# A change to a kernel

A Trainium2 kernel in raw Bass. Each change is traced through the code before it is run; then its result is given, and at the end why.

## The inputs

From the reference program:

~~~python
kernel_name = 'mk_hybrid_d2_jaxref_r8_948e2f'
~~~

The reference program's inputs, by name, type and shape:

~~~text
L0_attn_a_x: float32 [2, 1024, 128]
L0_attn_a_query_proj: float32 [16, 64, 128]
L0_attn_a_key_proj: float32 [128, 64]
L0_attn_a_value_proj: float32 [128, 64]
L0_attn_a_output_proj: float32 [128, 16, 64]
L0_attn_b_w_q: float32 [16, 64, 128]
L0_attn_b_w_k: float32 [16, 64, 128]
L0_attn_b_w_v: float32 [16, 64, 128]
L0_attn_b_w_o: float32 [128, 1024]
L0_ffn_weight: float32 [128, 128]
L0_ffn_bias: float32 [128]
L1_attn_a_Wq: float32 [128, 16, 64]
L1_attn_a_Wkv_down: float32 [128, 32]
L1_attn_a_Wk_up: float32 [32, 16, 64]
L1_attn_a_Wv_up: float32 [32, 16, 64]
L1_attn_a_Wout: float32 [16, 64, 128]
L1_attn_b_Q_w: float32 [16, 128, 64]
L1_attn_b_Q_b: float32 [16, 64]
L1_attn_b_K_w: float32 [16, 128, 64]
L1_attn_b_K_b: float32 [16, 64]
L1_attn_b_V_w: float32 [16, 128, 64]
L1_attn_b_V_b: float32 [16, 64]
L1_attn_b_O_w: float32 [16, 64, 128]
L1_attn_b_O_b: float32 [128]
L1_ffn_router: float32 [128, 8]
L1_ffn_experts_gate: float32 [8, 128, 64]
L1_ffn_experts_up: float32 [8, 128, 64]
L1_ffn_experts_down: float32 [8, 64, 128]
L1_ffn_shared_gate: float32 [128, 128]
L1_ffn_shared_up: float32 [128, 128]
L1_ffn_shared_down: float32 [128, 128]
~~~

## The kernel

This version passes the check below. Parts that the changes do not touch are left out, as marked.

~~~python
import numpy as np
import concourse.bass as bass
from concourse import mybir
from contextlib import ExitStack, contextmanager
F32 = mybir.dt.float32
F32R = mybir.dt.float32r
I32 = mybir.dt.int32
BF16 = mybir.dt.bfloat16
ALU = mybir.AluOpType
ACT = mybir.ActivationFunctionType
AX = mybir.AxisListType
B, S, D = 2, 1024, 128
T = B * S
P = 128
TILES = T // P
BANK = 512
GROUPS = T // BANK
TPG = BANK // P
H, HD = 16, 64
PAIRS = H // 2
# ... lines 21 to 23 left out
QB = 32
# ... lines 25 to 27 left out
EPS = 1e-5
# ... lines 29 to 32 left out
QUARTERS = 4
# ... lines 34 to 39 left out
        def sem(name):
            semaphores.append(nc.alloc_semaphore(name=name))
            return semaphores[-1]
# ... lines 43 to 45 left out
def chain(engine, sem):
    count = [0]
    def link(ins, behind=0):
        count[0] += 1
        ins.then_inc(sem, 1)
        if count[0] > behind:
            engine.wait_ge(sem, count[0] - behind)
    def settle():
        engine.wait_ge(sem, count[0])
    link.settle = settle
    return link
def setup_phase(nc, m, a, dram):
    with phase(nc) as (ctx, sem):
# ... lines 59 to 65 left out
        at, latent_weights = 2048, []
        for width in (D, LATENT, LATENT, D):
# ... lines 68 to 129 left out
        def _(dve):
            link = chain(dve, vchain)
# ... lines 132 to 161 left out
def quant_buffers(nc, ctx, m, tag, at, blocks):
    width = blocks * QB
    return ([m.scratch[:, at + 2 * n * width:at + 2 * (n + 1) * width].rearrange("p (h c) -> p h c", h=2)
             for n in range(4)],
            [ctx.enter_context(nc.sbuf_tensor(f"scale{n}_{tag}", [P, 2, blocks], F32)) for n in range(2)])
def quantise(nc, link, buffers, parts, blocks, ready):
# ... lines 168 to 171 left out
    def steps(part):
        src, out, half = part
        (y, power, z, up), (scale, inverse) = ([b[:, half, :] for b in some] for some in buffers)
        def wide(a):
            return a.unsqueeze(2).to_broadcast([P, blocks, QB])
        return (lambda: v.tensor_reduce(scale, split(src), AX.X, ALU.max, apply_absolute_value=True),
                lambda: v.tensor_scalar(scale, scale, 1.0 / FP6_MAX, 1e-30, ALU.mult, ALU.max),
                lambda: v.reciprocal(inverse, scale),
                lambda: v.tensor_tensor(split(y), split(src), wide(inverse), ALU.mult),
                lambda: v.tensor_scalar(power.bitcast(I32), y.bitcast(I32), 0x7F800000, None, ALU.bitwise_and),
                lambda: v.tensor_scalar(power, power, 1.0, None, ALU.max),
                lambda: v.scalar_tensor_tensor(z, power, big, y, ALU.mult, ALU.add),
                lambda: v.scalar_tensor_tensor(z, power, -big, z, ALU.mult, ALU.add),
                lambda: v.tensor_tensor(y, z, y, ALU.subtract),
                lambda: v.scalar_tensor_tensor(up, power, 1 / 16, y, ALU.mult, ALU.is_le),
                lambda: v.tensor_tensor(up, up, power, ALU.mult),
                lambda: v.scalar_tensor_tensor(z, up, -1 / 8, z, ALU.mult, ALU.add),
                lambda: v.tensor_tensor(split(out), split(z), wide(scale), ALU.mult))
    *most, last = zip(*(steps(part) for part in parts))
    for step in most:
        for one in step:
            link(one(), behind=len(parts) - 1)
# ... lines 194 to 200 stand in the diff
        var_ready, std_ready, shift_ready, turned = (sem(n) for n in ("var_ready", "std_ready", "shift_ready", "turned"))
        normed = [sem("normed_scalar"), sem("normed_vector")]
        vchain, quantised, copied, product = sem("vchain"), sem("quantised"), sem("copied"), sem("product")
        stats = ctx.enter_context(nc.sbuf_tensor(f"stats_{tag}", [P, TILES, 6], F32))
        mv = ctx.enter_context(nc.sbuf_tensor(f"mv_{tag}", [P, TILES, 2], F32))
        var, rstd, shift = (ctx.enter_context(nc.sbuf_tensor(f"{name}_{tag}", [P, TILES], F32))
                            for name in ("var", "rstd", "shift"))
        xn = m.scratch[:, 0:T].rearrange("p (t d) -> p t d", d=D)
# ... lines 209 to 215 stand in the diff
                for t in range(TPG):
# ... lines 217 to 257 stand in the diff
                    last = nc.vector.tensor_scalar(xn[:, t, :], m.x[:, t, :], mv[:, t, 0:1], rstd[:, t:t + 1],
                                                   ALU.subtract, ALU.mult)
# ... lines 260 to 266 stand in the diff
                    flat = [m.scratch[:, i * BANK:(i + 1) * BANK] for i in (g, g + 1)]
# ... lines 268 to 290 stand in the diff
    "a0": dict(q="wq0", k="wk0", v="wv0", o="wo0"),
    "a1": dict(q="wq1", k="wk1", v="wv1", o="wo1"),
    "a2": dict(q="wq_latent", k="kv_down4", v="kv_down2", o="wo_latent"),
# ... lines 294 to 305 left out
def attention_phase(nc, m, a, tag, dram, after, causal, biased=False, shared=False):
    with phase(nc) as (ctx, new_sem):
        def sem(name):
            return new_sem(f"{name}_{tag}")
        next_in, bias_scaled = sem("next_in"), sem("bias_scaled")
        bias_mm, bias_out = sem("bias_mm"), sem("bias_out")
        small_mm, small_out = sem("small_mm"), sem("small_out")
        rounded = sem("rounded")
# ... lines 314 to 320 stand in the diff
        HEADS = (slice(0, HD), slice(HD, P))
        SCALE = HD ** -0.5
        ITEMS = PAIRS * B
# ... lines 324 to 343 left out
        def unit(i, s):
            return 2 * i + s
# ... lines 346 to 359 left out
        use_of = {(kind, i, part): n for n, (_, kind, i, part) in enumerate(uses)}
        uses_at = {}
        for n, (g, kind, i, part) in enumerate(uses):
# ... lines 363 to 389 left out
        def _(pe):
            def scores(g):
# ... lines 392 to 394 left out
                if g == first_step(i, s):
                    pe.wait_ge(small_out, use_of["top", i, s] + 1)
                out, width = score[g % 2], BANK - lo
# ... lines 398 to 431 left out
            def mix_step(g):
                i, s, k, lo = step(g)
                pe.wait_ge(exped, g + 1)
                if k == 0:
                    pe.wait_ge(mixed_out, unit(i, s))
                if k == 0 and s == 0 and (not shared or i < B):
                    pe.wait_ge(small_out, use_of["v", i, 0 if shared else 1] + 1)
# ... lines 439 to 444 left out
            def use_small(n, kind, i, part):
                if n >= 1:
                    pe.wait_ge(small_out, n)
# ... lines 448 to 451 left out
                elif kind == "v":
                    width = HD if shared else P
# ... lines 454 to 457 left out
                elif kind == "top":
                    pe.wait_ge(max_ready, unit(i, part) + 1)
# ... lines 460 to 465 left out
                else:
                    pe.wait_ge(normed, unit(i, part) + 1)
# ... lines 468 to 497 left out
        def _(act):
            def exps(g):
# ... lines 500 to 505 left out
                elif k == 0 and i > 0:
                    act.wait_ge(small_mm, use_of["total", i - 1, s] + 1)
                act.activation(probabilities(g)[:, :, lo:BANK], score[g % 2][:, :, 0:BANK - lo], ACT.Exp)\
                    .then_inc(exped, 1)
            def take_mixed(i, s):
                u = unit(i, s)
                act.wait_ge(weighed, end_step(i, s))
                if u >= 2:
                    act.wait_ge(normed, u - 1)
                act.activation(a.mixed_raw[:, u % 2, :], mix, ACT.Copy).then_inc(mixed_out, 1)
            def take_small(n, kind, i, part):
# ... lines 517 to 539 left out
                elif kind == "top":
                    if i >= 1:
                        act.wait_ge(scored, end_step(i - 1, part))
                    for t in range(TPG):
                        last = act.activation(a.max_row[:, part, t * P:(t + 1) * P], small[:, 0:P], ACT.Copy,
# ... lines 545 to 551 stand in the diff
                for one in (g, g + 1):
                    if 0 <= one < TOTAL:
                        exps(one)
# ... lines 555 to 566 left out
        def _(dve):
            v = nc.vector
            def row_max(c):
# ... lines 570 to 572 left out
                if split_max[s]:
                    out = a.half_max[:, part, t % TPG, :]
                    if part == 0 and t % TPG == 0 and unit(i, s) > 0:
                        dve.wait_ge(max_ready, unit(i, s))
                else:
                    out = a.neg_max[:, s, 0, t % TPG:P:HD]
                    if t % TPG == 0 and i >= 1:
                        dve.wait_ge(small_mm, use_of["top", i - 1, s] + 1)
                last = v.tensor_reduce(out, chunk_ps[:, :, 0:hi - lo], AX.X, ALU.max, negate=True)
                last.then_inc(maxed, 1)
                if c % NS == last_chunk[s]:
                    if split_max[s]:
                        if i >= 1:
                            dve.wait_ge(small_mm, use_of["top", i - 1, s] + 1)
                        dve.wait_ge(maxed, c + 1)
                        v.tensor_reduce(a.neg_max[:, s, 0, :].rearrange("p (h t) -> p t h", h=2)[:, 0:TPG, :],
                                        a.half_max[:].rearrange("p a t h -> p t h a"), AX.X, ALU.min)\
                            .then_inc(max_ready, 1)
# ... lines 591 to 607 stand in the diff
                v.tensor_tensor(a.mixed[:], a.mixed_raw[:, u % 2, :], a.inverse[:], ALU.mult).then_inc(normed, 1)
            def add_out(n, i, s):
                dve.wait_ge(small_mm, n + 1)
                at = i % B * QT + s * TPG
                x = m.x[:, at:at + TPG, :]
                v.tensor_tensor(x, x, small.rearrange("p (t d) -> p t d", d=D), ALU.add).then_inc(small_out, 1)
            if biased:
                v.tensor_scalar(a.qk_bias[:, :, 0:1], a.qk_bias[:, :, 0:1], SCALE, None, ALU.mult)\
                    .then_inc(bias_scaled, 1)
                dve.wait_ge(bias_mm, 1)
                four = [1, TPG, D]
# ... lines 619 to 638 stand in the diff
        @block.gpsimd
        def _(pool):
            def round_off(n, kind, i, part):
                pool.wait_ge(small_out, n + 1)
                if i >= 2 and not (shared and kind == "k"):
                    pool.wait_ge(chunked, (i - 1) * NS)
                cols = slice(part * BANK, (part + 1) * BANK)
                if kind == "k":
                    src, dst = a.k[:, key_slot(i, 3), cols], a.k_near[:, key_slot(i, 2), cols]
                else:
                    src, dst = a.q[:, i % 3, cols], a.q_near[:, i % 2, cols]
                pool.tensor_copy(dst, src).then_inc(rounded, 1)
            def add_up(g):
# ... lines 652 to 658 left out
                pool.tensor_tensor(sums, sums, probabilities(g)[:, :, lo:BANK], ALU.add).then_inc(summed, 1)
# ... lines 660 to 687 left out
def stream_phase(nc, m, a, dram, after):
    with phase(nc) as (ctx, new_sem):
        def sem(name):
            return new_sem(f"{name}_stream")
        next_in = sem("next_in")
        small_mm, small_out = sem("small_mm"), sem("small_out")
        rounded = sem("rounded")
# ... lines 695 to 701 stand in the diff
        chunk_ps, mix, small = m.ps[:, 4:6, :], m.ps[:, 6, :], m.ps[:, 7, :]
        HEADS = (slice(0, HD), slice(HD, P))
        SCALE = HD ** -0.5
        QT = S // P
        layers = [dict(tag="a0", causal=False, shared=True), dict(tag="a1", causal=True, shared=False)]
# ... lines 707 to 712 left out
        for n, layer in enumerate(layers):
            for b in range(B):
                for pair in range(PAIRS):
                    if pair == 0 or not layer["shared"]:
# ... lines 717 to 722 left out
        ITEMS, TOTAL = len(items), len(all_steps)
# ... lines 724 to 737 left out
        def unit(i, s):
            return 2 * i + s
# ... lines 740 to 745 left out
        def when(i):
            if layer_of(i)["causal"]:
                at = {("top", 0): -6, ("top", 1): 2, ("total", 0): 7, ("out", 0): 13, ("total", 1): 15, ("out", 1): 22,
                      ("q", 0): -15, ("q", 1): -12}
            else:
                at = {("top", 0): -2, ("top", 1): 6, ("total", 0): 11, ("out", 0): 18, ("total", 1): 19, ("out", 1): 26,
# ... lines 752 to 758 left out
        NORM_DVE = {("stats", 0): 2, ("stats", 1): 3, ("gather", 0): 5, ("invert", 0): 6, ("stats", 2): 42,
                    ("stats", 3): 44, ("gather", 1): 45, ("invert", 1): 47} | {("quantise", n): 9 + n for n in range(26)}
        NORM_ACT = {("root", 0): 5, ("even", 0): 7, ("even", 1): 8, ("root", 1): 46, ("even", 2): 48, ("even", 3): 49}
# ... lines 762 to 768 stand in the diff
        uses.sort()
        use_of = {(kind, i, part): n for n, (_, kind, i, part) in enumerate(uses)}
        uses_at, dve_at, act_at = {}, {}, {}
        for n, (g, kind, i, part) in enumerate(uses):
# ... lines 773 to 793 left out
        BT = S // P
# ... lines 795 to 797 left out
        at = 5 * S
# ... lines 799 to 801 left out
        mv = m.scratch[:, at + 6 * BT:at + 8 * BT].rearrange("p (t c) -> p t c", c=2)
        var, rstd, shift = (m.scratch[:, at + n * BT:at + (n + 1) * BT] for n in (8, 9, 10))
        block = ctx.enter_context(nc.Block())
        @block.sync
        def _(sp):
            last = owners[B - 1][-1]
            sp.wait_ge(small_mm, use_of["out", last, 1] + 1)
# ... lines 809 to 811 left out
        def _(pe):
            def scores(g):
# ... lines 814 to 816 left out
                if g == first_step(i, s):
                    pe.wait_ge(small_out, use_of["top", i, s] + 1)
                out, width = score[g % 2], BANK - lo
# ... lines 820 to 853 left out
            def mix_step(g):
                i, s, k, lo = step(g)
                pe.wait_ge(exped, g + 1)
                if k == 0:
                    pe.wait_ge(mixed_out, unit(i, s))
                    if s == 0 and starts_owner(i):
                        pe.wait_ge(small_out, use_of["v", i, 0 if layer_of(i)["shared"] else 1] + 1)
# ... lines 861 to 866 left out
            def project(kind, i, part):
                _, b, pair, _ = items[i]
# ... lines 869 to 871 left out
            def values(i, part):
                _, b, pair, _ = items[i]
                shared = layer_of(i)["shared"]
                width = HD if shared else P
# ... lines 876 to 880 left out
            def use_small(n, kind, i, part):
                if n >= 1:
                    pe.wait_ge(small_out, n)
# ... lines 884 to 887 left out
                elif kind == "top":
                    pe.wait_ge(max_ready, unit(i, part) + 1)
# ... lines 890 to 895 left out
                elif kind == "out":
                    pe.wait_ge(normed, unit(i, part) + 1)
# ... lines 898 to 900 left out
                elif kind == "turn":
                    if part < 2:
                        pe.wait_ge(quantised, 2 * i + part + 1)
# ... lines 904 to 931 left out
        def _(act):
            def exps(g):
# ... lines 934 to 939 left out
                elif k == 0 and i > 0:
                    act.wait_ge(small_mm, use_of["total", i - 1, s] + 1)
                act.activation(probabilities(g)[:, :, lo:BANK], score[g % 2][:, :, 0:BANK - lo], ACT.Exp)\
                    .then_inc(exped, 1)
            def take_mixed(i, s):
                u = unit(i, s)
                act.wait_ge(weighed, end_step(i, s))
                if u >= 2:
                    act.wait_ge(normed, u - 1)
                act.activation(a.mixed_raw[:, u % 2, :], mix, ACT.Copy).then_inc(mixed_out, 1)
            def take_small(n, kind, i, part):
# ... lines 951 to 968 left out
                elif kind == "top":
                    if i >= 1:
                        act.wait_ge(scored, end_step(i - 1, part))
                    for t in range(TPG):
                        last = act.activation(a.max_row[:, part, t * P:(t + 1) * P], small[:, 0:P], ACT.Copy,
# ... lines 974 to 980 stand in the diff
                    last = act.activation(m.xn_t[:, at:at + BANK], small, ACT.Copy)
                last.then_inc(small_out, 1)
            def root(n, part):
                act.wait_ge(var_ready, 2 * n + part + 1)
                act.activation(var, var, ACT.Sqrt).then_inc(std_ready, 1)
            def make_even(n, part):
                base = norms[n][1] * BT
                act.wait_ge(shift_ready, 2 * n + part // 2 + 1)
                if part >= 2:
                    act.wait_ge(small_mm, use_of["turn", n, part - 2] + 1)
                for t in range(part % 2 * TPG, part % 2 * TPG + TPG):
                    last = act.activation(even_tiles[:, t, :], m.x[:, base + t, :], ACT.Identity, bias=shift[:, t:t + 1],
                                          scale=rstd[:, t:t + 1])
# ... lines 994 to 1016 left out
        def _(dve):
            v = nc.vector
            link = chain(dve, norm_step)
            def row_max(c):
# ... lines 1021 to 1024 left out
                if split:
                    out = a.half_max[:, part, t % TPG, :]
                    if part == 0 and t % TPG == 0 and unit(i, s) > 0:
                        dve.wait_ge(max_ready, unit(i, s))
                else:
                    out = a.neg_max[:, s, 0, t % TPG:P:HD]
                    if t % TPG == 0 and i >= 1:
                        dve.wait_ge(small_mm, use_of["top", i - 1, s] + 1)
# ... lines 1033 to 1035 left out
                if ends and split:
                    if i >= 1:
                        dve.wait_ge(small_mm, use_of["top", i - 1, s] + 1)
                    dve.wait_ge(maxed, c + 1)
                    v.tensor_reduce(a.neg_max[:, s, 0, :].rearrange("p (h t) -> p t h", h=2)[:, 0:TPG, :],
                                    a.half_max[:].rearrange("p a t h -> p t h a"), AX.X, ALU.min)\
                        .then_inc(max_ready, 1)
# ... lines 1043 to 1059 stand in the diff
                v.tensor_tensor(a.mixed[:], a.mixed_raw[:, u % 2, :], a.inverse[:], ALU.mult).then_inc(normed, 1)
            def add_out(n, i, s):
                dve.wait_ge(small_mm, n + 1)
# ... lines 1063 to 1066 left out
            def add_to_x(b, part):
                at = b * BT + part * TPG
                x = m.x[:, at:at + TPG, :]
                v.tensor_tensor(x, x, small.rearrange("p (t d) -> p t d", d=D), ALU.add).then_inc(small_out, 1)
            def norm_work(kind, n, part):
                base = norms[n][1] * BT
                if kind == "stats":
                    first = use_of["line", n, part % 2] if part >= 2 else use_of["out", norms[n][2], part % 2]
                    dve.wait_ge(small_out, first + 1)
# ... lines 1076 to 1078 left out
                elif kind == "gather":
# ... lines 1080 to 1082 left out
                    v.tensor_scalar(var, mv[:, :, 1], EPS, None, ALU.add).then_inc(var_ready, 1)
                elif kind == "invert":
                    dve.wait_ge(std_ready, 2 * n + part + 1)
                    link(v.reciprocal(rstd, var))
                    v.scalar_tensor_tensor(shift, mv[:, :, 0], -1.0, rstd, ALU.mult, ALU.mult).then_inc(shift_ready, 1)
# ... lines 1088 to 1091 left out
                else:
                    if part == 24:
                        link.settle()
                    quantise_step(part // 2, part % 2).then_inc(quantised, 1)
            def quantise_step(part, half):
# ... lines 1097 to 1111 left out
                if part == 3:
                    return v.tensor_tensor(split(y), split(even), wide(inverse_scale), ALU.mult)
# ... lines 1114 to 1117 left out
                if part == 6:
                    return v.scalar_tensor_tensor(z, power, big, y, ALU.mult, ALU.add)
                if part == 7:
                    return v.scalar_tensor_tensor(z, power, -big, z, ALU.mult, ALU.add)
                if part == 8:
                    return v.tensor_tensor(y, z, y, ALU.subtract)
                if part == 9:
                    return v.scalar_tensor_tensor(up, power, 1 / 16, y, ALU.mult, ALU.is_le)
                if part == 10:
                    return v.tensor_tensor(up, up, power, ALU.mult)
# ... lines 1128 to 1140 stand in the diff
                        add_out(n, i, part)
                    elif kind in BY_VECTOR:
                        add_line(n, i, part)
            for g in range(BEGIN, LAST + 1):
                if g % 2 == 0:
                    take_small(g - 1)
                if 0 <= g + LEAD < TOTAL:
                    row_max(g + LEAD)
                if g % 2 == 1:
# ... lines 1150 to 1157 stand in the diff
        def _(pool):
            shape_constants(nc, pool, a, sem)
            def round_off(n, kind, i, part):
                pool.wait_ge(small_out, n + 1)
                cols = slice(part * BANK, (part + 1) * BANK)
                if kind == "k":
                    if owner(i) >= 2:
                        pool.wait_ge(chunked, owner_done(owner(i) - 2))
                    src, dst = a.k[:, owner(i) % 3, cols], a.k_near[:, owner(i) % 2, cols]
                else:
                    if i >= 2:
                        pool.wait_ge(chunked, begins[i - 1])
                    src, dst = a.q[:, i % 3, cols], a.q_near[:, i % 2, cols]
                pool.tensor_copy(dst, src).then_inc(rounded, 1)
            def add_up(g):
# ... lines 1173 to 1179 left out
                pool.tensor_tensor(sums, sums, probabilities(g)[:, :, lo:BANK], ALU.add).then_inc(summed, 1)
# ... lines 1181 to 1186 left out
def latent_phase(nc, m, a, tag, dram, after):
    with phase(nc) as (ctx, new_sem):
        def sem(name):
            return new_sem(f"{name}_{tag}")
        next_in, cleared = sem("next_in"), sem("cleared")
        small_mm, small_out, rounded = sem("small_mm"), sem("small_out"), sem("rounded")
        chunked, maxed, max_ready = sem("chunked"), sem("maxed"), sem("max_ready")
        scored, exped, weighed, mixed_out = sem("scored"), sem("exped"), sem("weighed"), sem("mixed_out")
        inverted, normed = sem("inverted"), sem("normed")
# ... lines 1196 to 1199 left out
        UNITS = S // QW
        ITEMS = H // 4 * B
# ... lines 1202 to 1206 left out
        first = [steps.index((s, 0)) for s in range(UNITS)]
        chunks = []
        for s in range(UNITS):
            t, u = 2 * s, 2 * s + 1
            if s == 0:
                groups = [[(t, 0, P, 0, 0), (u, 0, 2 * P, P, 0)]]
            elif s == 1:
                groups = [[(t, 0, 3 * P, 0, 0)], [(u, 0, 4 * P, 0, 0)]]
            elif s == 2:
                groups = [[(t, 0, BANK, 0, 0)], [(u, 0, BANK, 0, 0)],
                          [(t, BANK, P, 0, 1), (u, BANK, 2 * P, P, 1)]]
            else:
                groups = [[(t, 0, BANK, 0, 0)], [(u, 0, BANK, 0, 0)], [(t, BANK, 3 * P, 0, 1)],
# ... lines 1220 to 1231 left out
        def width(s, n):
# ... lines 1233 to 1237 left out
        def unit(i, s):
            return UNITS * i + s
# ... lines 1240 to 1246 left out
        use_of = {(kind, i, part): n for n, (_, kind, i, part) in enumerate(uses)}
        uses_at = {}
        for n, (g, kind, i, part) in enumerate(uses):
# ... lines 1250 to 1258 left out
        def _(sp):
# ... lines 1260 to 1263 left out
            sp.wait_ge(next_in, (4 + 1 + PAIRS) * 16)
        @block.tensor
        def _(pe):
            def scores(g):
# ... lines 1268 to 1270 left out
                if n == 0:
                    pe.wait_ge(small_out, use_of["top", i, s] + 1)
# ... lines 1273 to 1314 left out
            def mix_step(g):
                i, s, n = step(g)
                pe.wait_ge(exped, g + 1)
                if n == 0:
                    pe.wait_ge(mixed_out, unit(i, s))
                    if i < B and s == 0:
                        pe.wait_ge(small_out, use_of["v", i, 0] + 1)
# ... lines 1322 to 1330 left out
            def use_small(n, kind, i, part):
                if n >= 1:
                    pe.wait_ge(small_out, n)
# ... lines 1334 to 1342 left out
                elif kind == "top":
                    pe.wait_ge(max_ready, unit(i, part) + 1)
                    for t in range(2):
                        last = nc.tensor.transpose(small[:, t * P:(t + 1) * P], a.neg_max[:, part % 2, t, :], m.ident[:])
                else:
                    pe.wait_ge(normed, unit(i, part) + 1)
# ... lines 1349 to 1365 left out
        def _(act):
# ... lines 1367 to 1373 left out
            def take_mixed(i, s):
                u = unit(i, s)
                act.wait_ge(weighed, end_step(i, s))
                if u >= 2:
                    act.wait_ge(normed, u - 1)
                act.activation(a.mixed_raw[:, u % 2, :], mix, ACT.Copy).then_inc(mixed_out, 1)
            def take_small(n, kind, i, part):
# ... lines 1381 to 1395 left out
                last.then_inc(small_out, 1)
# ... lines 1397 to 1407 left out
        def _(dve):
            v = nc.vector
            def row_max(c):
# ... lines 1411 to 1413 left out
                if u >= 2 and not split_max[s] and (c % NC == 0 or chunks[c % NC - 1][0] != s):
                    dve.wait_ge(small_mm, use_of["top", (u - 2) // UNITS, (u - 2) % UNITS] + 1)
# ... lines 1416 to 1421 left out
                if c % NC == last_chunk[s]:
                    dve.wait_ge(maxed, c + 1)
                    if split_max[s]:
                        dve.wait_ge(small_mm, use_of["top", (u - 2) // UNITS, (u - 2) % UNITS] + 1)
# ... lines 1426 to 1430 left out
            def invert(i, s, half):
                u, cols = unit(i, s), slice(half * P, (half + 1) * P)
                if half == 0:
                    dve.wait_ge(mixed_out, u + 1)
                    if u >= 1:
                        dve.wait_ge(normed, u)
                v.reciprocal(a.inverse[:, cols], a.mixed_raw[:, u % 2, QW + half * P:QW + (half + 1) * P])\
                    .then_inc(inverted, 1)
# ... lines 1439 to 1445 left out
            inverts_at = {end_step(i, s) + 1: (i, s) for i in range(ITEMS) for s in range(UNITS)}
# ... lines 1447 to 1460 left out
        def _(pool):
            def round_off(n, kind, i, part):
# ... lines 1463 to 1465 left out
                cols = slice(part * BANK, (part + 1) * BANK)
# ... lines 1467 to 1478 left out
            norms_at = {end_step(i, s) + 1: (i, s) for i in range(ITEMS) for s in range(UNITS)}
# ... lines 1480 to 1485 left out
def experts_phase(nc, m, a, tag, then_norm=False, out=None):
    with phase(nc) as (ctx, new_sem):
        def sem(name):
            return new_sem(f"{name}_{tag}")
        def sb(name, shape):
            return ctx.enter_context(nc.sbuf_tensor(f"{name}_{tag}", shape, F32))
        var_ready, std_ready, shift_ready, turned, copied = (sem(n) for n in ("var_ready", "std_ready", "shift_ready",
                                                                              "turned", "copied"))
        normed = [sem("normed_scalar"), sem("normed_vector")]
        routed, shifted, exped, weights_ready = sem("routed"), sem("shifted"), sem("exped"), sem("weights_ready")
        weights_turned, weights_out, vchain = sem("weights_turned"), sem("weights_out"), sem("vchain")
        gated, upped, spread = sem("gated"), sem("upped"), sem("spread")
        silued, hidden, downed, summed_out = sem("silued"), sem("hidden"), sem("downed"), sem("summed_out")
        first_mul, coef_low, stored = sem("first_mul"), sem("coef_low"), sem("stored")
        stats, mv = sb("stats", [P, TILES, 6]), sb("mv", [P, TILES, 2])
        var, rstd, shift = (sb(name, [P, TILES]) for name in ("var", "rstd", "shift"))
# ... lines 1502 to 1520 left out
        def turns_at(i):
# ... lines 1522 to 1532 left out
        def _(pe):
# ... lines 1534 to 1542 left out
            def route(g):
                pe.wait_ge(copied, g + 1)
# ... lines 1545 to 1568 left out
            def spread_weights(i):
# ... lines 1570 to 1576 left out
                nc.tensor.matmul(m.ps[:, 4 + i % 2, :], m.spread[:, c * P:(c + 1) * P],
                                 coef_t[:, g * BANK:(g + 1) * BANK], start=True, stop=True).then_inc(spread, 1)
# ... lines 1579 to 1617 left out
        def _(act):
            def root(n, tiles):
                act.wait_ge(var_ready, n)
                act.activation(var[:, tiles], var[:, tiles], ACT.Sqrt).then_inc(std_ready, 1)
                act.wait_ge(shift_ready, n)
            def normalise(g):
# ... lines 1624 to 1626 left out
                last.then_inc(normed[0], 1)
            def copy_out(n, g):
                bank = g if n else 4 + g % 3
                act.wait_ge(turned, n * GROUPS + g + 1)
                act.activation(m.xn_t[:, g * BANK:(g + 1) * BANK], m.ps[:, bank, :], ACT.Copy).then_inc(copied, 1)
# ... lines 1632 to 1672 left out
        def _(dve):
            link = chain(dve, vchain)
# ... lines 1675 to 1681 left out
            def gather(first, end):
# ... lines 1683 to 1685 left out
                v.tensor_scalar(var[:, first:end], mv[:, first:end, 1], EPS, None, ALU.add).then_inc(var_ready, 1)
            def invert(n, first, end):
                dve.wait_ge(std_ready, n)
                link(v.reciprocal(rstd[:, first:end], var[:, first:end]))
                v.scalar_tensor_tensor(shift[:, first:end], mv[:, first:end, 0], -1.0, rstd[:, first:end],
                                       ALU.mult, ALU.mult).then_inc(shift_ready, 1)
            def normalise(g):
# ... lines 1693 to 1695 left out
                last.then_inc(normed[1], 1)
# ... lines 1697 to 1703 left out
            def weigh(i):
# ... lines 1705 to 1708 left out
                dve.wait_ge(spread, i - i // CHUNKS)
# ... lines 1710 to 1713 left out
            def low_part(g):
                dve.wait_ge(weights_out, g + 1)
                cols = slice(g * BANK, (g + 1) * BANK)
                v.tensor_tensor(coef_t[LOW:, cols], m.ps[0:EXPERTS, 7, :], coef_t[0:EXPERTS, cols].bitcast(F32),
                                ALU.subtract).then_inc(coef_low, 1)
            def add_experts(g):
                dve.wait_ge(downed, (g + 1) * CHUNKS)
                x = m.x[:, g * TPG:(g + 1) * TPG, :]
                v.tensor_tensor(x, x, m.ps[:, 6, :].rearrange("p (t d) -> p t d", d=D), ALU.add).then_inc(summed_out, 1)
# ... lines 1723 to 1729 left out
            dve.wait_ge(routed, GROUPS)
# ... lines 1731 to 1749 left out
            v.scalar_tensor_tensor(coef[:], rank[:], 2.0, prob[:], ALU.is_lt, ALU.mult).then_inc(weights_ready, 1)
# ... lines 1751 to 1773 left out
            if then_norm:
                dve.wait_ge(summed_out, GROUPS)
# ... lines 1776 to 1781 left out
def build(nc, dram, out):
    with ExitStack() as ctx:
        def sb(name, shape, dt=F32):
            return ctx.enter_context(nc.sbuf_tensor(name, shape, dt))
# ... lines 1786 to 1791 left out
        m.spread = sb("spread_of", [LOW + EXPERTS, EXPERTS * ED], F32R)
# ... lines 1793 to 1817 left out
        a.later = sb("later", [P, 2, P], BF16)
        a.row_mask = sb("row_mask", [P, TPG])
        a.half_max = sb("half_max", [P, 2, TPG, 2])
# ... lines 1821 to 1826 stand in the diff
        setup_phase(nc, m, a, dram)
        def attention(tag, after=None, **how):
# ... lines 1829 to 1835 stand in the diff
        experts_phase(nc, m, a, "m1", out=out)
def pairs(w):
    return np.ascontiguousarray(np.asarray(w).reshape(PAIRS, 2, D, HD).transpose(0, 2, 1, 3).reshape(PAIRS, D, P))
def kernel(**inputs):
# ... lines 1840 to 1843 left out
    q_bias, k_bias = (i[b + n].reshape(PAIRS, P, 1) for n in ("Q_b", "K_b"))
# ... lines 1845 to 1877 left out
~~~

## The check

Each version is built for the chip and then run in the instruction-level simulator with its race detector on. The run must end, and the outputs must be finite and agree with the reference within bounds. A version can fail by a data race, a semaphore race, a deadlock, NaN or inf, wrong values, a read of memory that it has not written, or a refusal by the build. The simulator fills memory that was never written with NaN and refuses most reads of bytes that still belong to an earlier tile.

## Change 1, to the kernel above

~~~diff
--- before.py
+++ after.py
@@ -194,7 +194,7 @@
     link.settle()
     for one in last:
         one().then_inc(ready, 1)
-def norm_phase(nc, m, tag, linear=False):
+def norm_phase(nc, m, tag, linear=False, first=0):
     with phase(nc) as (ctx, new_sem):
         def sem(name):
             return new_sem(f"{name}_{tag}")
@@ -209,7 +209,8 @@
         buffers = quant_buffers(nc, ctx, m, tag, T, TPG * NQ)
         block = ctx.enter_context(nc.Block())
         def normed_by(n, g):
-            return GROUPS // 2 * n + g // 2 + 1
+            return (GROUPS - first) // 2 * n + (g - first) // 2 + 1
+        groups, some_tiles, used = range(first, GROUPS), range(first * TPG, TILES), slice(first * TPG, TILES)
         @block.tensor
         def _(pe):
             def turn(g):
@@ -217,41 +218,41 @@
                     last = nc.tensor.transpose(m.ps[:, 4 + g, t * P:(t + 1) * P], xn[:, g * TPG + t, :], m.ident[:])
                 last.then_inc(turned, 1)
             if linear:
-                for pair in range(0, GROUPS, 2):
+                for pair in groups[::2]:
                     for g in (pair, pair + 1):
-                        pe.wait_ge(quantised, g + 1)
+                        pe.wait_ge(quantised, g - first + 1)
                         turn(g)
                     for g in (pair, pair + 1):
-                        pe.wait_ge(copied, g + 1)
+                        pe.wait_ge(copied, g - first + 1)
                         nc.tensor.matmul(m.ps[:, g, :], m.ones_row[:], m.ffn_bias[:], start=True, stop=False)
                         for t in range(TPG):
                             at = g * BANK + t * P
                             last = nc.tensor.matmul(m.ps[:, g, t * P:(t + 1) * P], m.xn_t[:, at:at + P],
                                                     m.ffn_wt[:], start=False, stop=t == TPG - 1)
                         last.then_inc(product, 1)
-            for g in range(GROUPS):
+            for g in groups:
                 pe.wait_ge(normed[g % 2], normed_by(int(linear), g))
                 turn(g)
         @block.vector
         def _(dve):
             link = chain(dve, vchain)
             def measure(add, n):
-                for g in range(GROUPS):
+                for g in groups:
                     tiles = slice(g * TPG, (g + 1) * TPG)
                     if add:
-                        dve.wait_ge(product, g + 1)
+                        dve.wait_ge(product, g - first + 1)
                         link(nc.vector.tensor_tensor(m.x[:, tiles, :], m.x[:, tiles, :],
                                                      m.ps[:, g, :].rearrange("p (t d) -> p t d", d=D), ALU.add))
                     for t in range(g * TPG, (g + 1) * TPG):
                         last = nc.vector.bn_stats(stats[:, t, :], m.x[:, t, :])
                 link(last)
-                for t in range(TILES):
+                for t in some_tiles:
                     last = nc.vector.bn_aggr(mv[:, t, :], stats[:, t, :])
                 link(last)
-                nc.vector.tensor_scalar(var[:], mv[:, :, 1], EPS, None, ALU.add).then_inc(var_ready, 1)
+                nc.vector.tensor_scalar(var[:, used], mv[:, used, 1], EPS, None, ALU.add).then_inc(var_ready, 1)
                 dve.wait_ge(std_ready, n + 1)
-                link(nc.vector.reciprocal(rstd[:], var[:]))
-                nc.vector.scalar_tensor_tensor(shift[:], mv[:, :, 0], -1.0, rstd[:], ALU.mult, ALU.mult)\
+                link(nc.vector.reciprocal(rstd[:, used], var[:, used]))
+                nc.vector.scalar_tensor_tensor(shift[:, used], mv[:, used, 0], -1.0, rstd[:, used], ALU.mult, ALU.mult)\
                     .then_inc(shift_ready, 1)
             def normalise(g):
                 for t in range(g * TPG, (g + 1) * TPG):
@@ -260,7 +261,7 @@
                 last.then_inc(normed[1], 1)
             measure(False, 0)
             if linear:
-                for g in range(0, GROUPS, 2):
+                for g in groups[::2]:
                     normalise(g + 1)
                     for engine in normed:
                         dve.wait_ge(engine, normed_by(0, g))
@@ -268,23 +269,23 @@
                     quantise(nc, link, buffers, [(one, one, half) for half, one in enumerate(flat)], TPG * NQ,
                              quantised)
                 measure(True, 1)
-            for g in range(1, GROUPS, 2):
+            for g in groups[1::2]:
                 normalise(g)
         @block.scalar
         def _(act):
             for n in range(1 + linear):
                 act.wait_ge(var_ready, n + 1)
-                nc.scalar.activation(var[:], var[:], ACT.Sqrt).then_inc(std_ready, 1)
+                nc.scalar.activation(var[:, used], var[:, used], ACT.Sqrt).then_inc(std_ready, 1)
                 act.wait_ge(shift_ready, n + 1)
-                for g in range(0, GROUPS, 2):
+                for g in groups[::2]:
                     if n:
-                        act.wait_ge(turned, g + 1)
+                        act.wait_ge(turned, g - first + 1)
                     for t in range(g * TPG, (g + 1) * TPG):
                         last = nc.scalar.activation(xn[:, t, :], m.x[:, t, :], ACT.Identity, bias=shift[:, t:t + 1],
                                                     scale=rstd[:, t:t + 1])
                     last.then_inc(normed[0], 1)
-                for g in range(GROUPS):
-                    act.wait_ge(turned, n * GROUPS + g + 1)
+                for g in groups:
+                    act.wait_ge(turned, n * len(groups) + g - first + 1)
                     nc.scalar.activation(m.xn_t[:, g * BANK:(g + 1) * BANK], m.ps[:, 4 + g, :], ACT.Copy)\
                         .then_inc(copied, 1)
 LAYERS = {
@@ -314,7 +315,8 @@
         chunked, maxed, max_ready = sem("chunked"), sem("maxed"), sem("max_ready")
         scored, exped, summed = sem("scored"), sem("exped"), sem("summed")
         weighed, mixed_out = sem("weighed"), sem("mixed_out")
-        inverted, normed = sem("inverted"), sem("normed")
+        total_turned, inverted = sem("total_turned"), sem("inverted")
+        spread, normed = sem("spread"), sem("normed")
         w = weights_of(a, tag)
         score = [m.ps[:, 0:2, :], m.ps[:, 2:4, :]]
         chunk_ps, mix, small = m.ps[:, 4:6, :], m.ps[:, 6, :], m.ps[:, 7, :]
@@ -545,7 +547,7 @@
                                               scale=a.row_mask[:, t:t + 1])
                 else:
                     if unit(i, part) >= 1:
-                        act.wait_ge(inverted, QUARTERS * unit(i, part))
+                        act.wait_ge(total_turned, unit(i, part))
                     last = act.activation(a.total[:], small, ACT.Copy)
                 last.then_inc(small_out, 1)
             for g in range(BEGIN, LAST, 2):
@@ -591,17 +593,28 @@
                     else:
                         dve.wait_ge(maxed, c + 1)
                         v.sem_inc(max_ready, 1)
-            def invert(i, s, quarter):
-                u, width = unit(i, s), BANK // QUARTERS
-                cols = slice(quarter * width, (quarter + 1) * width)
-                if quarter == 0:
-                    dve.wait_ge(small_out, use_of["total", i, s] + 1)
-                    if u >= 1:
-                        dve.wait_ge(normed, u)
-                v.reciprocal(a.inverse[:, cols], a.total[:, cols]).then_inc(inverted, 1)
+            def turn_total(i, s):
+                dve.wait_ge(small_out, use_of["total", i, s] + 1)
+                if unit(i, s) >= 1:
+                    dve.wait_ge(inverted, unit(i, s))
+                v.transpose(a.turned[:], a.total[:]).then_inc(total_turned, 1)
+            def invert(i, s):
+                u = unit(i, s)
+                dve.wait_ge(total_turned, u + 1)
+                if u >= 1:
+                    dve.wait_ge(spread, u)
+                v.reciprocal(a.inverses[:], a.turned[:].rearrange("p (b q) -> p b q", q=QB)[:, :, 0])\
+                    .then_inc(inverted, 1)
+            def spread_inverse(i, s):
+                u = unit(i, s)
+                dve.wait_ge(inverted, u + 1)
+                if u >= 1:
+                    dve.wait_ge(normed, u)
+                v.transpose(a.inverse[:].rearrange("p (b q) -> p b q", q=QB),
+                            a.inverses[:].unsqueeze(2).to_broadcast([P, BANK // QB, QB])).then_inc(spread, 1)
             def normalise(i, s):
                 u = unit(i, s)
-                dve.wait_ge(inverted, QUARTERS * (u + 1))
+                dve.wait_ge(spread, u + 1)
                 dve.wait_ge(mixed_out, u + 1)
                 if u >= 1:
                     dve.wait_ge(small_mm, use_of["out", (u - 1) // 2, (u - 1) % 2] + 1)
@@ -619,20 +632,23 @@
                 v.tensor_tensor(a.y_bias[:].rearrange("p (t d) -> p t d", d=D),
                                 mix[0:1, 0:D].unsqueeze(1).to_broadcast(four),
                                 m.o_bias[:].unsqueeze(1).to_broadcast(four), ALU.add).then_inc(bias_out, 1)
-            inverts_at, norms_at = {}, {}
+            turns_at, inverts_at, norms_at = {}, {}, {}
             for i in range(ITEMS):
                 for s in range(2):
                     at = i * NS + when["total", s] + 1
-                    for quarter in range(QUARTERS):
-                        inverts_at[at + quarter] = (i, s, quarter)
-                    norms_at[at + QUARTERS] = (i, s)
+                    turns_at[at] = (i, s)
+                    inverts_at[at + 1] = (i, s)
+                    norms_at[at + 4] = (i, s)
             for g in range(BEGIN, LAST + 1):
                 if 0 <= g + LEAD < TOTAL:
                     row_max(g + LEAD)
                 if g in norms_at:
                     normalise(*norms_at[g])
+                if g in turns_at:
+                    turn_total(*turns_at[g])
                 if g in inverts_at:
                     invert(*inverts_at[g])
+                    spread_inverse(*inverts_at[g])
                 for n, kind, i, part in uses_at.get(g - 1, ()):
                     if kind == "out":
                         add_out(n, i, part)
@@ -695,7 +711,8 @@
         chunked, maxed, max_ready = sem("chunked"), sem("maxed"), sem("max_ready")
         scored, exped, summed = sem("scored"), sem("exped"), sem("summed")
         weighed, mixed_out = sem("weighed"), sem("mixed_out")
-        inverted, normed = sem("inverted"), sem("normed")
+        total_turned, inverted = sem("total_turned"), sem("inverted")
+        spread, normed = sem("spread"), sem("normed")
         norm_step, var_ready, std_ready = sem("norm_step"), sem("var_ready"), sem("std_ready")
         shift_ready, even_ready, quantised = sem("shift_ready"), sem("even_ready"), sem("quantised")
         score = [m.ps[:, 0:2, :], m.ps[:, 2:4, :]]
@@ -762,7 +779,7 @@
         uses = [(begins[i] + at, kind, i, part) for i in range(ITEMS) for (kind, part), at in when(i).items()]
         norms = []
         for i, (n, b, pair, _) in enumerate(items):
-            if n + 1 < len(layers) and pair == PAIRS - 1:
+            if (n + 1 < len(layers) or b + 1 < B) and pair == PAIRS - 1:
                 norms.append((begins[i] + when(i)["out", 1], b, i))
         uses += [(start + at, kind, n, part) for n, (start, _, _) in enumerate(norms)
                  for (kind, part), at in NORM_USES.items()]
@@ -974,7 +991,7 @@
                                               scale=a.row_mask[:, t:t + 1])
                 elif kind == "total":
                     if unit(i, part) >= 1:
-                        act.wait_ge(inverted, QUARTERS * unit(i, part))
+                        act.wait_ge(total_turned, unit(i, part))
                     last = act.activation(a.total[:], small, ACT.Copy)
                 else:
                     at = norms[i][1] * S + part % 2 * BANK
@@ -1043,17 +1060,28 @@
                 elif ends:
                     dve.wait_ge(maxed, c + 1)
                     v.sem_inc(max_ready, 1)
-            def invert(i, s, quarter):
-                u, width = unit(i, s), BANK // QUARTERS
-                cols = slice(quarter * width, (quarter + 1) * width)
-                if quarter == 0:
-                    dve.wait_ge(small_out, use_of["total", i, s] + 1)
-                    if u >= 1:
-                        dve.wait_ge(normed, u)
-                v.reciprocal(a.inverse[:, cols], a.total[:, cols]).then_inc(inverted, 1)
+            def turn_total(i, s):
+                dve.wait_ge(small_out, use_of["total", i, s] + 1)
+                if unit(i, s) >= 1:
+                    dve.wait_ge(inverted, unit(i, s))
+                v.transpose(a.turned[:], a.total[:]).then_inc(total_turned, 1)
+            def invert(i, s):
+                u = unit(i, s)
+                dve.wait_ge(total_turned, u + 1)
+                if u >= 1:
+                    dve.wait_ge(spread, u)
+                v.reciprocal(a.inverses[:], a.turned[:].rearrange("p (b q) -> p b q", q=QB)[:, :, 0])\
+                    .then_inc(inverted, 1)
+            def spread_inverse(i, s):
+                u = unit(i, s)
+                dve.wait_ge(inverted, u + 1)
+                if u >= 1:
+                    dve.wait_ge(normed, u)
+                v.transpose(a.inverse[:].rearrange("p (b q) -> p b q", q=QB),
+                            a.inverses[:].unsqueeze(2).to_broadcast([P, BANK // QB, QB])).then_inc(spread, 1)
             def normalise(i, s):
                 u = unit(i, s)
-                dve.wait_ge(inverted, QUARTERS * (u + 1))
+                dve.wait_ge(spread, u + 1)
                 dve.wait_ge(mixed_out, u + 1)
                 if u >= 1:
                     dve.wait_ge(small_mm, use_of["out", (u - 1) // 2, (u - 1) % 2] + 1)
@@ -1128,13 +1156,13 @@
                 if part == 11:
                     return v.scalar_tensor_tensor(z, up, -1 / 8, z, ALU.mult, ALU.add)
                 return v.tensor_tensor(split(even), split(z), wide(scale), ALU.mult)
-            inverts_at, norms_at = {}, {}
+            turns_at, inverts_at, norms_at = {}, {}, {}
             for i in range(ITEMS):
                 for s in range(2):
                     at = begins[i] + when(i)["total", s] + 1
-                    for quarter in range(QUARTERS):
-                        inverts_at[at + quarter] = (i, s, quarter)
-                    norms_at[at + QUARTERS] = (i, s)
+                    turns_at[at] = (i, s)
+                    inverts_at[at + 1] = (i, s)
+                    norms_at[at + 4] = (i, s)
             def take_small(g):
                 for n, kind, i, part in uses_at.get(g, ()):
                     if kind == "out":
@@ -1150,8 +1178,11 @@
                     take_small(g - 1)
                 if g in norms_at:
                     normalise(*norms_at[g])
+                if g in turns_at:
+                    turn_total(*turns_at[g])
                 if g in inverts_at:
                     invert(*inverts_at[g])
+                    spread_inverse(*inverts_at[g])
                 for work in dve_at.get(g, ()):
                     norm_work(*work)
         @block.gpsimd
@@ -1821,6 +1852,7 @@
         a.max_row = sb("max_row", [P, 2, BANK], F32R)
         a.mixed_raw = sb("mixed_raw", [P, 2, BANK])
         a.mixed, a.total, a.inverse = sb("mixed", [P, BANK]), sb("total", [P, BANK]), sb("inverse", [P, BANK])
+        a.turned, a.inverses = sb("turned", [P, BANK]), sb("inverses", [P, BANK // QB])
         a.pick = sb("pick", [P, P], F32R)
         a.ones = sb("ones", [P, HD])
         a.shifted_ident, a.causal = sb("shifted_ident", [P, 2, P], BF16), sb("causal", [P, 2, P], BF16)
@@ -1829,7 +1861,7 @@
             attention_phase(nc, m, a, tag, dram, after, **how)
         norm_phase(nc, m, "n0")
         stream_phase(nc, m, a, dram, "a2")
-        norm_phase(nc, m, "n2", linear=True)
+        norm_phase(nc, m, "n2", linear=True, first=GROUPS // B)
         latent_phase(nc, m, a, "a2", dram, "a3")
         experts_phase(nc, m, a, "m0", then_norm=True)
         attention("a3", causal=True, biased=True)
~~~

### Trace

1. The hunks, in order.
- `norm_phase` gains `first`. It rebases the waits on `quantised`, `copied`, `product`, `turned` and `normed`, and slices `var`, `rstd`, `shift` and `mv` by `used`.
- Attention and stream gain semaphores `total_turned` and `spread`. ACT's rewrite of `a.total` waits on `total_turned`.
- Four quarter reciprocals become `turn_total`, `invert` and `spread_inverse`, through `a.turned` and `a.inverses`. `turns_at` is new.
- Stream `norms` also takes batch 0 of the last layer.
- `build` adds two SBUF buffers, and n2 is called with `first=GROUPS // B`.

2. `norm_phase` with `first=2`: `groups` is 2, 3; `some_tiles` is 8..15; `groups[::2]` is [2] and `groups[1::2]` is [3]. `normed_by(0, 2)` = 1 and `normed_by(1, 3)` = 2. Each of the two `normed` semaphores is raised once per round, so both values are reached exactly. With `first=0` every expression reduces to the old one, so n0 is unchanged.

3. Linear round on PE: `quantised` is awaited at 1 and 2, and `quantise` raises `ready` once for each of two parts. `copied` is awaited at 1 and 2, and ACT copies groups 2 and 3. `product` reaches 2, awaited as 1 and 2. In round n=1 ACT awaits `turned` at `g - first + 1` = 1 before rewriting group 2, then at `n * len(groups) + g - first + 1` = 3 and 4. PE makes four turns in all. The counts agree.

4. Could ACT overwrite `m.xn_t` in round 1 while PE's matmuls read it? ACT first waits `var_ready` 2, which DVE issues after `product` 2 and the stats. DVE rewrites `xn` group 3 only after `measure(True, 1)`, behind `product` 2, so both earlier turns are over. Closed.

5. Are unwritten statistics read? `bn_stats` and `bn_aggr` write tiles 8..15. The add, Sqrt, reciprocal and shift all use `used` = 8:16, and `normalise` and ACT's Identity activations together touch tiles 8..15. No unwritten byte is read.

6. Who now serves batch 0 in n2's place? In `norms`, items with n=0 qualify as before, and n=1, b=0, pair 7 is added. The list grows from 2 to 3. The waits `2 * n + part + 1` on `var_ready` and `2 * n + part // 2 + 1` on `shift_ready` continue at 5, 6 for n=2, in list order. The printed norm kinds hold stats, gather, root, invert, even, quantise, turn and line, then a second round of statistics: the same chain as `linear=True`. The printed projection lines of n2 name `m.ffn_wt`; the stream's line matmul is left out.

7. Where does the third norm fall? The causal layer has 12 steps per item (totals at 7 and 15; 4 + 8 key blocks), the other 16. Norm 1 starts at `begins[i] + 26`, ten steps into layer 1's first item. Norm 2 starts at `begins[i] + 22`, also ten steps into a causal item. So its small uses interleave with the causal uses at the same offsets, with the same parity. The printed NORM tables run to about 49 steps, and 96 belong to batch 1, so the work appears to fit. `NORM_USES` is left out.

8. Does norm 2 overwrite live data? Its x rows are batch 0; `first = ... use_of["out", norms[n][2], part % 2]` holds stats until that batch's last residual add. It writes batch 0 of `m.xn_t`, whose layer 1 readers are projections of batch 0 items, earlier in PE order than the last "out". Batch 1 items touch the other half. The shared `rstd` and `shift`: DVE rewrites `rstd` after `std_ready` of the new root, and ACT's `make_even` of the prior norm is ahead of that root on ACT. The Trainium skill's "PSUM — Partial Sum Buffer" page calls the ScalarE queue strict FIFO, and the root's completion increment follows it. Closed.

9. Arithmetic of the new inverse. `a.total` holds one sum per head and query, repeated over that head's 64 partitions. With 32×32 blocks, turned[32a+i, 32b+j] = total[32a+j, 32b+i]. Column j=0 gives inverses[32a+i, b] = 1/total for query 32b+i. The spread input has inverses[32a+i, b] in all 32 columns, so inverse[32a+i, 32b+j] = inverses[32a+j, b], the inverse for query 32b+j. Blocks never mix partitions 0-63 with 64-127. The values are right, including b=15.

10. Legality: all operands are fp32 in SBUF, 128 partitions, 512 columns, both multiples of 32. The skill's "VectorE: DVE Perf Modes" page gives VectorE 32×32 block transposes into SBUF. One input is a stride-0 broadcast shaped [P, 16, 32]. Could the builder refuse a step of 0 or a 3-D pattern there? The Trainium skill does not say. It is a read operand with partitions on dim 0, and each innermost run of 32 matches a block.

11. Data hazards, unit u:
- ACT rewrites `a.total` after `total_turned >= u`, so the turn of u-1 has read it.
- `turn_total` waits on its "total" use in `small_out` and on `inverted >= u`, so `a.turned` is free.
- `invert` waits `total_turned >= u + 1` and `spread >= u`, freeing `a.inverses`.
- `spread_inverse` waits `inverted >= u + 1` and `normed >= u`, freeing `a.inverse`.
- `normalise` waits `spread >= u + 1`.
At u=0 only the producer waits are present; for u=31 in attention all are. Each of `total_turned`, `inverted`, `spread` and `normed` has one incrementing engine, one increment per unit. Same-engine reads after writes are all covered by waits.

12. Can DVE block on its own later work? In the causal stream, totals at 7, 15, then 19: turns at 8, 16, 20; inverts at 9, 17, 21; norms at 12, 20, 24. At 20 `normalise` precedes `turn_total` in the loop, and the spread at 21 finds `normed` raised. Layer change: prior norm at 20+4=24, next turn at 16+8=24, spread at 25. The old code finished inverting at +3 and the new one at +1, with `norms_at` still at +4. ACT's `total_turned` is met earlier than the old wait. In `attention_phase`, `when` is left out, but the old code needed `normed >= u` at offset 0, and the new one needs it a step later. No cycle.

13. Space: `turned` adds 2048 bytes and `inverses` 64 per partition. The total cannot be formed from the printed lines. Two more semaphores per phase is small growth. No printed line still waits on `QUARTERS * ...` for `inverted`; latent keeps its own count.

14. Weighing: no printed line yields a fault. The riskiest new access is the transpose from the broadcast `a.inverses`. Its data are ordered by `dve.wait_ge(inverted, u + 1)` and its destination by `dve.wait_ge(normed, u)`. Residual risk is a build refusal of that operand, SBUF space, or an unprinted line tied to two norms. The forecast is a pass.

Verdict before the run: it passes the check (chance of passing: 80 in 100).

### Result

The version passed the check. It also gave the right result on a Trainium2 chip.

## Why change 1 passed

A near version read memory that it had not written, or went out of bounds:

~~~text
RuntimeError: Attempt to read data for sbuf tensor mv_n2 (id: 71) accessed memory that's potentially conflicting with
  - mv_n0 (line 205, 
~~~

From that version to this one:

~~~diff
--- before.py
+++ after.py
@@ -211,5 +211,5 @@
         def normed_by(n, g):
             return (GROUPS - first) // 2 * n + (g - first) // 2 + 1
-        groups, some_tiles = range(first, GROUPS), range(first * TPG, TILES)
+        groups, some_tiles, used = range(first, GROUPS), range(first * TPG, TILES), slice(first * TPG, TILES)
         @block.tensor
         def _(pe):
@@ -250,8 +250,8 @@
                     last = nc.vector.bn_aggr(mv[:, t, :], stats[:, t, :])
                 link(last)
-                nc.vector.tensor_scalar(var[:], mv[:, :, 1], EPS, None, ALU.add).then_inc(var_ready, 1)
+                nc.vector.tensor_scalar(var[:, used], mv[:, used, 1], EPS, None, ALU.add).then_inc(var_ready, 1)
                 dve.wait_ge(std_ready, n + 1)
-                link(nc.vector.reciprocal(rstd[:], var[:]))
-                nc.vector.scalar_tensor_tensor(shift[:], mv[:, :, 0], -1.0, rstd[:], ALU.mult, ALU.mult)\
+                link(nc.vector.reciprocal(rstd[:, used], var[:, used]))
+                nc.vector.scalar_tensor_tensor(shift[:, used], mv[:, used, 0], -1.0, rstd[:, used], ALU.mult, ALU.mult)\
                     .then_inc(shift_ready, 1)
             def normalise(g):
@@ -276,5 +276,5 @@
             for n in range(1 + linear):
                 act.wait_ge(var_ready, n + 1)
-                nc.scalar.activation(var[:], var[:], ACT.Sqrt).then_inc(std_ready, 1)
+                nc.scalar.activation(var[:, used], var[:, used], ACT.Sqrt).then_inc(std_ready, 1)
                 act.wait_ge(shift_ready, n + 1)
                 for g in groups[::2]:
~~~

The easiest place to break was the half-range norm. With `first=GROUPS // B` = 2, `groups` is 2, 3 and `some_tiles` is 8..15, so in `mv_n2`, shaped `[P, TILES, 2]`, the `bn_aggr` loop fills only half of the 16 tiles. Tiles 0..7 get no write under that name. The line that keeps this right is `used = slice(first * TPG, TILES)`, 8:16, applied to every whole-row operation.

The near version had the same narrowed loops but still ran `nc.vector.tensor_scalar(var[:], mv[:, :, 1], EPS, ...)`. The message names a read of `mv_n2` "potentially conflicting with" `mv_n0`. The bytes of tiles 0..7 still counted as the earlier norm's tensor. That `tensor_scalar` is the likely reader, since it is the first to take the full `mv`; the later `shift` line also takes all 16 tiles in `mv[:, :, 0]`. The message does not print the instruction.

The rule comes from the check and the message: for most reads, a tensor's bytes must be written under its own name before they are read, even if the result is never used. With `used`, the add, Sqrt, reciprocal and shift touch 8:16 only, which is what `bn_aggr` wrote and what `normalise` and ACT's Identity activations together read. The n0 call has `first=0`, where `used` is 0:16 and the loops fill all of it.

The trace in hindsight. The forecast was right. Step 5 decided it: writes to tiles 8..15 matched against reads of 8:16, exactly the lines in which the near version differs. Recounts hold: `quantised` 1 and 2, `turned` 1 then 3 and 4, three norms with waits at 5 and 6, turns at 8, 16, 20, and 2048 plus 64 new bytes.

Steps 6, 7 and 8 leaned on left-out lines (the line matmul, `NORM_USES`, the 12 and 16 steps per item, the projection order); step 12 on the left-out `when`. Step 13 could form no total. The result settles the doubts left in steps 10, 13 and 14: the step-0 transpose operand was accepted, SBUF space sufficed, and the third norm gave right values. The chip run was right as well.

Step 14 ranked the broadcast transpose as riskiest; the near failure lay in step 5's place.

To carry over. When a loop over tiles is narrowed to part of a freshly allocated statistics buffer, check every whole-buffer operation on it: a `[:]` left behind reads bytes still owned by an earlier tensor, even where the result is unused.
